# A change to a kernel

A Trainium2 kernel in raw Bass. Each change is traced through the code before it is run; then its result is given, and at the end why.

## The inputs

From the reference program:

~~~python
kernel_name = 'mk_decoder_postln_d2_seqx_r8_8c6f00'
~~~

The reference program's inputs, by name, type and shape:

~~~text
x: float32 [16, 56, 256]
ctx_2048: float32 [16, 1500, 256]
mask_BxS2_ff1: float32 [16, 1500]
mask_1xSxS2_ff0: float32 [1, 56, 1500]
L0_attn_ln_gamma: float32 [256]
L0_attn_ln_beta: float32 [256]
L0_attn_W_in: float32 [768, 256]
L0_attn_b_in: float32 [768]
L0_attn_short_w: float32 [768, 3]
L0_attn_short_b: float32 [768]
L0_attn_k: float32 [256, 512]
L0_attn_conv_bias: float32 [256]
L0_attn_W_out: float32 [256, 256]
L0_attn_b_out: float32 [256]
L0_xattn_Wq: float32 [256, 256]
L0_xattn_bq: float32 [256]
L0_xattn_Wk: float32 [256, 256]
L0_xattn_bk: float32 [256]
L0_xattn_Wv: float32 [256, 256]
L0_xattn_bv: float32 [256]
L0_xattn_Wqf: float32 [64, 16]
L0_xattn_Wkf: float32 [64, 16]
L0_xattn_Wo: float32 [256, 256]
L0_xattn_bo: float32 [256]
L0_ffn_wg: float32 [8, 256]
L0_ffn_w1: float32 [8, 256, 352]
L0_ffn_w2: float32 [8, 176, 256]
L1_attn_w_q: float32 [256, 256]
L1_attn_w_k: float32 [256, 256]
L1_attn_w_v: float32 [256, 256]
L1_attn_w_o: float32 [256, 256]
L1_xattn_Wq: float32 [256, 2048]
L1_xattn_bq: float32 [2048]
L1_xattn_Wk: float32 [256, 512]
L1_xattn_bk: float32 [512]
L1_xattn_Wv: float32 [256, 512]
L1_xattn_bv: float32 [512]
L1_xattn_Wo: float32 [2048, 256]
L1_xattn_qn_w: float32 [128]
L1_xattn_kn_w: float32 [128]
L1_ffn_gate_w: float32 [16, 256]
L1_ffn_w_gate: float32 [16, 176, 256]
L1_ffn_w_up: float32 [16, 176, 256]
L1_ffn_w_down: float32 [16, 256, 176]
~~~

## The kernel

This version passes the check below. Parts that the changes do not touch are left out, as marked.

~~~python
from contextlib import ExitStack
import concourse.bass as bass
from concourse import mybir
F32 = mybir.dt.float32
BF16 = mybir.dt.bfloat16
ALU = mybir.AluOpType
ACT = mybir.ActivationFunctionType
AX = mybir.AxisListType
P = 128
B = 16
S = 56
SP = 64
# ... lines 13 to 19 left out
for _name, _n in (("gamma", 2), ("beta", 2), ("b_in", 6), ("short_w", 18), ("short_b", 6), ("conv_bias", 2),
                  ("filt", 64), ("bq0", 2), ("bk0", 2), ("bq1", 16), ("bk1", 4), ("bv1", 4), ("qn", 1), ("kn", 1)):
# ... lines 22 to 25 left out
    def __init__(self, eng, sem, base=0):
        self.eng, self.sem, self.base, self.n = eng, sem, base, 0
# ... lines 28 to 36 left out
class Env:
# ... lines 38 to 52 left out
        self.ps = ctx.enter_context(nc.psum_tensor("ps", [P, 8, 512], F32))
    def sb(self, ctx, name, shape, dt):
        return ctx.enter_context(self.nc.sbuf_tensor(name, shape, dt))
    def sem(self, name):
        self.stage_sems.append(self.nc.alloc_semaphore(name))
        return self.stage_sems[-1]
# ... lines 59 to 62 left out
    def col(self, name, i=0):
        at = COLS[name] + i
        return self.cols[:, at:at + 1]
# ... lines 66 to 118 left out
def long_conv_layer(env):
    nc, dram, ps = env.nc, env.dram, env.ps
# ... lines 121 to 124 left out
    with ExitStack() as ctx:
# ... lines 126 to 208 left out
        def _(act):
            act.wait_ge(small_loaded, 32)
            for u in range(NT // 2):
                act.wait_ge(pre.t_ready, u + 1)
                for k in range(KD):
                    m = act.activation(env.x_chan[:, k, u * 2 * P:(u + 1) * 2 * P],
                                       ps[:, u % 2, k * 2 * P:(k + 1) * 2 * P], ACT.Identity,
                                       bias=env.col("beta", k), scale=env.col("gamma", k))
                m.then_inc(pre.chan_ready, 1)
            for i in range(2 * NE):
                e, h = i // 2, i % 2
                act.wait_ge(up_ps, i + 1)
                act.activation(up[:, e, 2 * SP + h * HALF:2 * SP + (h + 1) * HALF], ps[:, 2 + i % 6, :],
                               ACT.Identity, bias=env.col("b_in", e)).then_inc(up_ready, 1)
            for n, s in enumerate(order):
                act.activation(diag[:, n, :], env.ident[:, :], ACT.Copy,
                               scale=env.col("filt", TAPS + s % TAPS)).then_inc(diag_ready, 1)
# ... lines 226 to 233 left out
        def _(v):
# ... lines 235 to 239 left out
            def short_conv(e):
                v.wait_ge(up_ready, 2 * e + 2)
                c.link(v.tensor_scalar(tap[:, 0, :], up[:, e, 2 * SP:], env.col("short_w", 3 * e + 2),
                                       env.col("short_b", e), ALU.mult, ALU.add))
                c.link(v.scalar_tensor_tensor(tap[:, 1, :], up[:, e, SP:SP + TOK], env.col("short_w", 3 * e + 1),
                                              tap[:, 0, :], ALU.mult, ALU.add))
                c.link(v.scalar_tensor_tensor(uc[:, e, :], up[:, e, 0:TOK], env.col("short_w", 3 * e),
# ... lines 247 to 253 left out
            c.link(v.tensor_scalar(y[:, 0, :], uc[:, 4, :], env.col("conv_bias", 0), None, ALU.mult))
            for s in order:
                lo, hi = max(s, 0), min(B + s, B)
                c.link(v.scalar_tensor_tensor(shifted(y, 0, 0, lo, hi), shifted(uc, 4, s, lo, hi),
                                              env.col("filt", s % TAPS), shifted(y, 0, 0, lo, hi),
# ... lines 259 to 264 left out
            c.link(v.scalar_tensor_tensor(y[:, 1, :], uc[:, 5, :], env.col("conv_bias", 1), y[:, 1, :],
# ... lines 266 to 279 left out
NS = 1500
TT = 125
NTT = NS // TT
GT = 4
NG = NTT // GT
GN = GT * TT
# ... lines 286 to 289 left out
def context_state(env):
    nc, dram, ps = env.nc, env.dram, env.ps
    with ExitStack() as ctx:
# ... lines 293 to 301 left out
        kh = env.sb(ctx, "kh", [P, NG, 2, GN], BF16)
        kl = env.sb(ctx, "kl", [P, NG, 2, GN], BF16)
# ... lines 304 to 310 left out
        c_loaded = [env.sem(f"cs_c_loaded{g}") for g in range(NG)]
# ... lines 312 to 335 left out
        def _(sp):
# ... lines 337 to 341 left out
            with sp.Fori(0, B) as i:
                for g in range(NG):
                    sp.wait_ge(c_ready, i * NG + g + 1)
                    sp.dma_start(c32[:, :, g * GN:(g + 1) * GN],
                                 dram["ctx_t"][i, :, :, g * GN:(g + 1) * GN]).then_inc(c_loaded[g], 16)
        @block.gpsimd
        def _(pool):
            pool.sem_inc(c_ready, NG)
# ... lines 350 to 355 left out
            with pool.Fori(0, B) as i:
                for g in range(NG):
                    pool.wait_ge(c_hi, i * NG + g + 1)
                    at = slice(g * GN, (g + 1) * GN)
                    pool.tensor_tensor(cl[:, :, at], c32[:, :, at], ch[:, :, at], ALU.subtract).then_inc(c_ready, 1)
        @block.tensor
        def _(pe):
            cs = (ch, cl)
            def keys(i, g):
                pe.wait_ge(c_ready, i * NG + g + 1 + NG)
                for c in range(2):
                    pe.wait_ge(kt_ready, (i * NG + g + 1) * 2 + c - 1)
                    for n, (k, (a, b)) in enumerate((k, ab) for k in range(KD) for ab in THREE):
                        m = pe.matmul(ps[:, c, 0:GN], wk(a, k, c), cs[b][:, k, g * GN:(g + 1) * GN],
# ... lines 370 to 377 left out
            def features(i, t):
                g, j = t // GT, t % GT
                for c in range(2):
                    n = 2 * t + c
                    if j == 0:
                        pe.wait_ge(kt_ready, (i * NG + g + 1) * 2 + c + 1)
                    pe.wait_ge(f_ready, i * 2 * NTT + n + 1)
                    for q, (a, b) in enumerate(THREE):
                        m = pe.matmul(ps[0:TT, 3 + n % 3, :], (kh, kl)[a][:, g, c, j * TT:(j + 1) * TT], wf(b),
# ... lines 387 to 403 left out
            def batch(i, last):
                for t in range(NTT):
                    if t % GT == 0:
                        g = t // GT + 1
                        if g < NG:
# ... lines 409 to 423 left out
        def _(act):
            def keys(i, g):
                for c in range(2):
                    act.wait_ge(kt_ps, (i * NG + g) * 2 + c + 1)
                    act.activation(kh[:, g, c, :], ps[:, c, 0:GN], ACT.Identity,
                                   bias=env.col("bk0", c)).then_inc(kt_hi, 1)
            def context(i, g):
                act.wait_ge(c_loaded[g], 16 * (i + 1))
                at = slice(g * GN, (g + 1) * GN)
                act.activation(ch[:, :, at], c32[:, :, at], ACT.Copy).then_inc(c_hi, 1)
            def batch(i, last):
                for t in range(NTT):
                    if t % GT == 0:
                        g = t // GT + 1
                        if g < NG:
# ... lines 439 to 467 left out
        def _(v):
            def keys(i, g):
                for c in range(2):
                    v.wait_ge(kt_hi, (i * NG + g) * 2 + c + 1)
                    v.scalar_tensor_tensor(kl[:, g, c, :], ps[:, c, 0:GN], env.col("bk0", c), kh[:, g, c, :],
                                           ALU.add, ALU.subtract).then_inc(kt_ready, 1)
            def batch(i, last):
                for t in range(NTT):
                    if t % GT == 0:
                        g = t // GT + 1
                        if g < NG:
# ... lines 479 to 511 left out
def linear_query(env):
    nc, dram, ps = env.nc, env.dram, env.ps
    HALF = TOK // 2
    with ExitStack() as ctx:
# ... lines 516 to 591 left out
        def _(act):
            for i in range(4):
                act.wait_ge(q_ps, i + 1)
                act.activation(qt[:, i // 2, i % 2 * HALF:(i % 2 + 1) * HALF], ps[:, i, :], ACT.Identity,
                               bias=env.col("bq0", i // 2)).then_inc(q_ready, 1)
# ... lines 597 to 624 left out
        env.kvbd = env.sb(ctx, "kvbd", [P, B, NPAIR, KVW], F32)
# ... lines 626 to 629 left out
def experts(env, tag, E, TOPK, renorm, names):
    nc, dram, ps = env.nc, env.dram, env.ps
# ... lines 632 to 634 left out
    N = HB * S
# ... lines 636 to 654 left out
        before = env.sb(ctx, f"{tag}_before", [P, E, E], F32)
        rank = env.sb(ctx, f"{tag}_rank", [P, NT, E], F32)
        wt = env.sb(ctx, f"{tag}_wt", [P, NT, E], F32)
        sem = lambda n: env.sem(f"{tag}_{n}")
# ... lines 659 to 867 left out
def ternary_attention_stage(env):
    nc, dram, ps = env.nc, env.dram, env.ps
# ... lines 870 to 872 left out
    with ExitStack() as ctx:
# ... lines 874 to 892 left out
        sem = lambda n: env.sem(f"ta_{n}")
# ... lines 894 to 931 left out
        def _(pe):
# ... lines 933 to 961 left out
            def weigh(t):
                pe.wait_ge(e_ready, t + 1)
                for g in range(4):
                    if t:
                        pe.wait_ge(p_ready, (t - 1) * 4 + g + 1)
                    for n in range(4):
                        m = pe.transpose(ps[0:S, 2 + g, n * P:(n + 1) * P], sc[:, t % 2, 4 * g + n, :], env.ident[:, :])
                    m.then_inc(p_ps, 1)
                pe.wait_ge(p_ready, 4 * t + 4)
                if t >= 2:
                    pe.wait_ge(o_used, t - 1)
                for h in range(2):
                    for n in range(NH):
                        m = pe.matmul(ps[h * SP:(h + 1) * SP, 6 + t % 2, n * HD:(n + 1) * HD],
                                      pt[:, n, h * SP:(h + 1) * SP], val[0:S, 2 * t + h, n * HD:(n + 1) * HD],
                                      start=(n == 0), stop=(n == NH - 1), skip_group_check=True)
                m.then_inc(o_ps, 1)
            pe.wait_ge(val_ready, B)
            scores(0)
            for t in range(NT):
                if t + 1 < NT:
                    scores(t + 1)
                weigh(t)
# ... lines 985 to 1089 left out
        env.qbuf = env.sb(ctx, "qbuf", [P, B + 1, 2, GH * S], BF16)
# ... lines 1091 to 1093 left out
def grouped_queries(env):
    nc, dram, ps, qbuf = env.nc, env.dram, env.ps, env.qbuf
    HB = B // 2
    N = HB * S
# ... lines 1098 to 1100 left out
    with ExitStack() as ctx:
# ... lines 1102 to 1108 left out
        sq = env.sb(ctx, "gq_sq", [P, 2, N], F32)
# ... lines 1110 to 1113 left out
        sem = lambda n: env.sem(f"gq_{n}")
# ... lines 1115 to 1139 left out
        def _(pe):
            pe.wait_ge(split_ready, 2)
            for j in range(U + 2):
# ... lines 1143 to 1150 left out
                if 0 <= j - 1 < U:
# ... lines 1152 to 1155 left out
                    for t in range(4):
                        m = pe.matmul(ps[0:QT, 3 + i % 2, t:t + 1], sq[:, i % 2, t * QT:(t + 1) * QT],
# ... lines 1158 to 1162 left out
                    if i >= 2:
                        pe.wait_ge(q_done, i - 1)
                    pe.matmul(ps[:, 5 + i % 2, 0:N], env.ones[0:QT, :],
                              dg[:, i % 2, :, :].rearrange("p t q -> p (t q)"), start=True, stop=True).then_inc(rb_ps, 1)
        @block.scalar
        def _(act):
            act.wait_ge(loaded, 16)
            act.activation(wh[:, :, :], w[:, :, :], ACT.Copy).then_inc(w_hi, 1)
            for i in range(U):
                h = i // 2
                act.wait_ge(q_ps, i + 1)
                if i >= 4:
                    act.wait_ge(q_done, i - 3)
                if i >= 2:
                    act.wait_ge(ss_ps, i - 1)
                act.activation(q32[:, i % 4, :], ps[:, i % 3, 0:N], ACT.Identity, bias=env.col("bq1", h))
                act.activation(sq[:, i % 2, :], ps[:, i % 3, 0:N], ACT.Square, bias=env.col("bq1", h)).then_inc(q_copied, 1)
        @block.vector
        def _(v):
            c = Count(v, v_own)
            v.tensor_scalar(coef[:, :], env.col("qn"), env.col("kn"), GD ** -0.5, ALU.mult, ALU.mult)
            c.link(v.tensor_copy(xh[:, :, :], env.x_chan[:, :, :]))
            v.tensor_tensor(xl[:, :, :], env.x_chan[:, :, :], xh[:, :, :], ALU.subtract).then_inc(split_ready, 1)
            v.wait_ge(w_hi, 1)
            v.tensor_tensor(wl[:, :, :], w[:, :, :], wh[:, :, :], ALU.subtract).then_inc(split_ready, 1)
            for j in range(U + 2):
                if j < U:
                    v.wait_ge(ss_ps, j + 1)
                    if j >= 2:
                        v.wait_ge(rs_ready, j - 1)
                    v.tensor_scalar(var[:, j % 2, :], ps[0:QT, 3 + j % 2, 0:4], 1.0 / GD, 1e-6,
                                    ALU.mult, ALU.add).then_inc(var_ready, 1)
                if j >= 2:
                    i = j - 2
                    h, f = i // 2, i % 2
                    v.wait_ge(rb_ps, i + 1)
                    c.link(v.scalar_tensor_tensor(qn[:, i % 2, :], q32[:, i % 4, :], coef[:, 0:1], ps[:, 5 + i % 2, 0:N],
                                                  ALU.mult, ALU.mult))
                    hi, lo = (qbuf[:, 1 + f * HB:1 + (f + 1) * HB, part, h * S:(h + 1) * S] for part in range(2))
                    src = qn[:, i % 2, :].rearrange("p (b s) -> p b s", s=S)
                    c.link(v.tensor_copy(hi, src))
                    v.tensor_tensor(lo, src, hi, ALU.subtract).then_inc(q_done, 1)
                if j < U:
                    v.wait_ge(rs_ready, j + 1)
                    v.tensor_tensor(dg[:, j % 2, :, :], bcast(env.ident[0:QT, 0:QT], 1, 4),
                                    bcast(rs[:, j % 2, :], 2, QT), ALU.mult).then_inc(dg_ready, 1)
def grouped_context(env):
    nc, dram, ps, qbuf = env.nc, env.dram, env.ps, env.qbuf
    CH = 3
    CT = NTT // CH
    BANK = (0, 1, 7)
    with ExitStack() as ctx:
        c32 = env.sb(ctx, "gc_c32", [P, KD, NS], F32)
        ch = env.sb(ctx, "gc_ch", [P, KD, NS], BF16)
        cl = env.sb(ctx, "gc_cl", [P, KD, NS], BF16)
        wh = env.sb(ctx, "gc_wh", [P, 2, KD, GKV * GD], BF16)
        wl = env.sb(ctx, "gc_wl", [P, 2, KD, GKV * GD], BF16)
        mask = env.sb(ctx, "gc_mask", [TT, NTT, S], F32)
        kh = env.sb(ctx, "gc_kh", [P, 2, NS], BF16)
        kl = env.sb(ctx, "gc_kl", [P, 2, NS], BF16)
        vb = env.sb(ctx, "gc_vb", [TT, GKV, NTT, VW], BF16)
        s = env.sb(ctx, "gc_s", [TT, 2, NTT, QN], F32)
        ph = env.sb(ctx, "gc_ph", [TT, 2, NTT, QN], BF16)
        pl = env.sb(ctx, "gc_pl", [TT, 2, NTT, QN], BF16)
        kvar = env.sb(ctx, "gc_kvar", [TT, 2, NTT], F32)
        rk = env.sb(ctx, "gc_rk", [TT, 2, NTT], F32)
        mt = env.sb(ctx, "gc_mt", [HQ, 2], F32)
        dg = env.sb(ctx, "gc_dg", [HQ, 2, HQ], F32)
        ro = env.sb(ctx, "gc_ro", [HQ, 2], F32)
        orow = env.sb(ctx, "gc_orow", [HQ, 2, GD], F32)
        sql = env.sb(ctx, "gc_sql", [P, NS], BF16)
        one16 = env.sb(ctx, "gc_one16", [P, 1], BF16)
        sqh = env.z[:, 4:, :].rearrange("p t d -> p (t d)")[:, 0:NS // 2].bitcast(BF16)
        sq = env.x_chan[:, :, :].rearrange("p k n -> p (k n)")[:, 0:NS]
        m4 = env.z[0:TT, 0:4, :].rearrange("p t d -> p (t d)")[:, 0:GT * QN].rearrange("p (t q) -> p t q", q=QN)
        sem = lambda n: env.sem(f"gc_{n}")
        w_loaded, w_hi, w_ready = sem("w_loaded"), sem("w_hi"), sem("w_ready")
        ones_ready = sem("ones_ready")
        c_loaded = [sem(f"c_loaded{g}") for g in range(NG)]
        c_hi = sem("c_hi")
# ... lines 1243 to 1248 stand in the diff
        var_ready = sem("var_ready")
        rk_ready = sem("rk_ready")
        v_ps, v_hi, v_ready = sem("v_ps"), sem("v_hi"), sem("v_ready")
        s_ps = sem("s_ps")
        s_used = sem("s_used")
        v_own = sem("v_own")
        mx_ready = sem("mx_ready")
        mt_ps = sem("mt_ps")
        dg_ready = sem("dg_ready")
        mb_ps = sem("mb_ps")
        d_ready = sem("d_ready")
        e_ready = sem("e_ready")
        p_hi, p_ready = sem("p_hi"), sem("p_ready")
        pv_ps = sem("pv_ps")
        ro_ready = sem("ro_ready")
        o_ready = sem("o_ready")
        ot_ps, ot_ready = sem("ot_ps"), sem("ot_ready")
        block = ctx.enter_context(nc.Block())
        def run(step):
            step(None, None, (0, 0))
            step(None, (0, 0), (0, 1))
            def batch(b, last):
                unit = lambda n: (b + n // GKV, n % GKV) if n < GKV or not last else None
                for k in range(GKV):
                    step(unit(k), unit(k + 1), unit(k + 2))
            return batch
        def units(eng, step):
            batch = run(step)
            with eng.Fori(0, B - 1) as b:
                batch(b, False)
            batch(B - 1, True)
        def number(unit):
            return unit[0] * GKV + unit[1]
        def renews(unit):
            if unit is None or unit[1] < GKV - 1 or (isinstance(unit[0], int) and unit[0] == B - 1):
                return None
            return unit[0] + 1
        @block.sync
        def _(sp):
            for n, name in enumerate(("wk1", "wv1")):
                sp.dma_start(c32[:, :, n * 512:(n + 1) * 512],
                             dram[name].rearrange("(k p) e -> p k e", p=P)).then_inc(w_loaded, 16)
            sp.dma_start(mask[:, :, :], dram["mask_t"]).then_inc(w_loaded, 16)
            sp.wait_ge(w_ready, 2)
            with sp.Fori(0, B) as b:
                for g in range(NG):
                    sp.wait_ge(c_ready, b * NG + g + 1)
                    sp.dma_start(c32[:, :, g * GN:(g + 1) * GN],
                                 dram["ctx_t"][b, :, :, g * GN:(g + 1) * GN]).then_inc(c_loaded[g], 16)
        def group(g):
            return slice(g * GN, (g + 1) * GN)
        @block.gpsimd
        def _(pool):
            pool.sem_inc(c_ready, NG)
            pool.memset(one16[:, :], 1.0)
            pool.memset(vb[:, :, :, 128:130], 1.0).then_inc(ones_ready, 1)
            pool.wait_ge(w_hi, 2)
            for n in range(2):
                pool.tensor_tensor(wl[:, n, :, :], c32[:, :, n * 512:(n + 1) * 512], wh[:, n, :, :],
                                   ALU.subtract).then_inc(w_ready, 1)
            def context(b, g):
                pool.wait_ge(c_hi, b * NG + g + 1)
                pool.tensor_tensor(cl[:, :, group(g)], c32[:, :, group(g)], ch[:, :, group(g)],
                                   ALU.subtract).then_inc(c_ready, 1)
            def low(unit, n):
                at = slice(n * CT, (n + 1) * CT)
                pool.wait_ge(p_hi, number(unit) * CH + n + 1)
                h = unit[1] % 2
                pool.tensor_tensor(pl[:, h, at, :], s[:, h, at, :], ph[:, h, at, :], ALU.subtract).then_inc(p_ready, 1)
            def step(w, s_, p):
                if renews(s_) is not None:
                    context(renews(s_), 1)
# ... lines 1321 to 1327 stand in the diff
                    pool.tensor_tensor(rk[:, p[1] % 2, :], kvar[:, p[1] % 2, :], env.minus_half[0:TT, 0:NTT],
                                       ALU.pow).then_inc(rk_ready, 1)
                if s_:
                    for n in range(CH):
                        low(s_, n)
                if renews(p) is not None:
                    context(renews(p), 0)
            for g in range(NG):
                context(0, g)
            units(pool, step)
        @block.tensor
        def _(pe):
            cs = (ch, cl)
            def keys(p, g):
                b, k = p
                if k == 0:
                    pe.wait_ge(c_ready, b * NG + g + 1 + NG)
                pe.wait_ge(v_ready, number(p) * NG + g + 1)
                for n, (c, (p1, p2)) in enumerate((c, ab) for c in range(KD) for ab in THREE):
                    m = pe.matmul(ps[:, BANK[g], 0:GN], (wh, wl)[p1][:, 0, c, k * GD:(k + 1) * GD],
                                  cs[p2][:, c, group(g)], start=(n == 0), stop=(n == 5))
                m.then_inc(k_ps, 1)
            def squares(p, g):
                pe.wait_ge(sq_ready, number(p) * NG + g + 1)
                for t in range(g * GT, (g + 1) * GT):
                    for part in (sqh, sql):
                        m = pe.matmul(ps[0:TT, 4, QN + t:QN + t + 1], part[:, t * TT:(t + 1) * TT], one16[:, :],
                                      start=(part is sqh), stop=(part is sql))
                if g == NG - 1:
                    m.then_inc(ss_ps, 1)
            def values(p, g):
                pe.wait_ge(k_ready, number(p) * NG + g + 1)
                for t in range(GT):
                    at = slice((g * GT + t) * TT, (g * GT + t + 1) * TT)
                    for n, (c, (p1, p2)) in enumerate((c, ab) for c in range(KD) for ab in THREE):
                        m = pe.matmul(ps[0:TT, BANK[g], t * GD:(t + 1) * GD], cs[p1][:, c, at],
                                      (wh, wl)[p2][:, 1, c, p[1] * GD:(p[1] + 1) * GD],
                                      start=(n == 0), stop=(n == 5))
                m.then_inc(v_ps, 1)
            def scores(unit, g):
                b, k = unit
                u = number(unit)
                if g == 0:
                    pe.wait_ge(k_ready, (u + 1) * NG)
                for t in range(g * GT, (g + 1) * GT):
                    if t % 2 == 0:
                        pe.wait_ge(s_used, u * (NTT // 2) + t // 2 + 1)
                    o = t % 2 * QN
                    for n, (p1, p2) in enumerate(THREE):
                        m = pe.matmul(ps[0:TT, 2 + t // 2 % 2, o:o + QN], (kh, kl)[p1][:, k % 2, t * TT:(t + 1) * TT],
                                      qbuf[:, b + 1, p2, k * QN:(k + 1) * QN], start=(n == 0), stop=(n == 2))
                    if t % 2:
                        m.then_inc(s_ps, 1)
            def weigh(w, n):
                k, u = w[1], number(w)
                if n == 0:
                    pe.wait_ge(v_ready, (u + 2) * NG)
                    pe.wait_ge(o_ready, u + 1)
                pe.wait_ge(p_ready, u * CH + n + 1)
                for t in range(n * CT, (n + 1) * CT):
                    for f in range(2):
                        for i, (p, lo, cols) in enumerate(((ph, 0, 129), (ph, 130, 128), (pl, 0, 129))):
                            m = pe.matmul(ps[0:HQ, 6, f * 130:f * 130 + cols], p[:, k % 2, t, f * HQ:(f + 1) * HQ],
                                          vb[:, k, t, lo:lo + cols], start=(t == 0 and f == 0 and i == 0),
                                          stop=(t == NTT - 1), skip_group_check=True)
                if n == CH - 1:
                    m.then_inc(pv_ps, 1)
            def maxima(unit):
                u = number(unit)
                pe.wait_ge(mx_ready, u + 1)
                if not (isinstance(u, int) and u == 0):
                    pe.wait_ge(d_ready, u * CH)
                for f in range(2):
                    m = pe.transpose(ps[0:HQ, 5, f * TT:(f + 1) * TT], m4[:, 0, f * HQ:(f + 1) * HQ],
                                     env.ident[0:TT, 0:TT])
                m.then_inc(mt_ps, 1)
            def spread(unit):
                pe.wait_ge(dg_ready, number(unit) + 1)
                pe.matmul(ps[0:TT, 5, 2 * TT:2 * TT + QN], env.ones[0:HQ, 0:TT],
                          dg[:, :, :].rearrange("p f q -> p (f q)"), start=True, stop=True).then_inc(mb_ps, 1)
            def turn(w, p):
                u = number(w)
                pe.wait_ge(o_ready, u + 2)
                if p:
                    pe.wait_ge(var_ready, number(p) + 1)
                for f in range(2):
                    m = pe.transpose(ps[:, 4, f * HQ:(f + 1) * HQ], orow[:, f, :], env.ident[0:HQ, 0:HQ])
                m.then_inc(ot_ps, 1)
            def step(w, s_, p):
                if s_:
                    scores(s_, 0)
                    scores(s_, 1)
                    values(s_, 1)
                    scores(s_, 2)
                if p:
                    keys(p, 0)
                if s_:
                    values(s_, 2)
                if p:
                    keys(p, 1)
                    if w:
# ... lines 1429 to 1449 stand in the diff
                if w:
                    if not p:
                        pe.wait_ge(ot_ready, number(w) + 1)
                    turn(w, p)
            pe.wait_ge(w_ready, 2)
            pe.wait_ge(ones_ready, 1)
            units(pe, step)
        @block.scalar
        def _(act):
            act.sem_inc(ot_ready, 1)
            act.sem_inc(o_ready, 1)
            act.wait_ge(w_loaded, 48)
            for n in range(2):
                act.activation(wh[:, n, :, :], c32[:, :, n * 512:(n + 1) * 512], ACT.Copy).then_inc(w_hi, 1)
            def context(b, g):
                act.wait_ge(c_loaded[g], 16 * (b + 1))
# ... lines 1466 to 1474 stand in the diff
                               ps[0:TT, BANK[g], :].rearrange("p (t d) -> p t d", t=GT), ACT.Copy).then_inc(v_hi, 1)
            def exps(unit, n):
                at = slice(n * CT, (n + 1) * CT)
                act.wait_ge(d_ready, number(unit) * CH + n + 1)
                act.activation(s[:, unit[1] % 2, at, :], s[:, unit[1] % 2, at, :], ACT.Exp).then_inc(e_ready, 1)
            def high(unit, n):
                at = slice(n * CT, (n + 1) * CT)
                act.wait_ge(e_ready, number(unit) * CH + n + 1)
                act.activation(ph[:, unit[1] % 2, at, :], s[:, unit[1] % 2, at, :], ACT.Copy).then_inc(p_hi, 1)
            def step(w, s_, p):
                def rest(g):
                    if s_:
                        values(s_, g)
                        if renews(s_) is not None:
                            context(renews(s_), g)
                rest(1)
                if p:
                    keys(p, 0)
                rest(2)
                if p:
                    keys(p, 1)
                    keys(p, 2)
                if s_:
                    for n in range(CH - 1):
                        exps(s_, n)
                        high(s_, n)
                if w:
                    act.wait_ge(pv_ps, number(w) + 1)
                    act.wait_ge(ro_ready, number(w) + 1)
                    for f in range(2):
                        m = act.activation(orow[:, f, :], ps[0:HQ, 6, f * 130:f * 130 + GD], ACT.Copy,
                                           scale=ro[:, f:f + 1])
                    m.then_inc(o_ready, 1)
                if s_:
                    exps(s_, CH - 1)
                    high(s_, CH - 1)
                if p:
                    values(p, 0)
                    if renews(p) is not None:
                        context(renews(p), 0)
                if w:
                    b, k = w
                    act.wait_ge(ot_ps, number(w) + 1)
                    act.activation(qbuf[:, b, :, :].rearrange("p a n -> p (a n)").bitcast(F32)[:, k * QN:(k + 1) * QN],
                                   ps[:, 4, 0:QN], ACT.Identity, bias=env.col("bv1", k)).then_inc(ot_ready, 1)
            for g in range(NG):
                context(0, g)
            act.wait_ge(ones_ready, 1)
            units(act, step)
        @block.vector
        def _(v):
            v.sem_inc(s_used, 2)
            v.sem_inc(v_ready, NG)
            OWN = 4
            def keys(p, g):
                v.wait_ge(k_hi, number(p) * NG + g + 1)
                v.scalar_tensor_tensor(kl[:, p[1] % 2, group(g)], ps[:, BANK[g], 0:GN], env.col("bk1", p[1]),
                                       kh[:, p[1] % 2, group(g)], ALU.add, ALU.subtract).then_inc(k_ready, 1)
            def variance(p):
                v.wait_ge(ss_ps, number(p) + 1)
                v.tensor_scalar(kvar[:, p[1] % 2, :], ps[0:TT, 4, QN:QN + NTT], 1.0 / GD, 1e-6,
                                ALU.mult, ALU.add).then_inc(var_ready, 1)
            def values(p, g):
                v.wait_ge(v_hi, number(p) * NG + g + 1)
                at = slice(g * GT, (g + 1) * GT)
                v.tensor_tensor(vb[:, p[1], at, 130:VW], ps[0:TT, BANK[g], :].rearrange("p (t d) -> p t d", t=GT),
                                vb[:, p[1], at, 0:GD], ALU.subtract).then_inc(v_ready, 1)
            def scaled(unit, g):
                k, u = unit[1], number(unit)
                if g == 0:
                    v.wait_ge(rk_ready, u + 1)
                for t in range(g * GT, (g + 1) * GT):
                    if t % 2 == 0:
                        v.wait_ge(s_ps, u * (NTT // 2) + t // 2 + 1)
                    o = t % 2 * QN
                    m = v.scalar_tensor_tensor(s[:, k % 2, t, :].rearrange("p (a q) -> p a q", q=S),
                                               ps[0:TT, 2 + t // 2 % 2, o:o + QN].rearrange("p (a q) -> p a q", q=S),
                                               rk[:, k % 2, t:t + 1], bcast(mask[:, t, :], 1, GR), ALU.mult, ALU.add)
                    if t % 2:
                        m.then_inc(s_used, 1)
            def first_tiles(unit):
                k, u = unit[1], number(unit)
# ... lines 1557 to 1560 left out
            def tree(unit, c):
                k, u = unit[1], number(unit)
# ... lines 1563 to 1567 left out
            def peaks(unit, c):
                v.wait_ge(mt_ps, number(unit) + 1)
# ... lines 1570 to 1573 left out
            def difference(unit, n):
                at = slice(n * CT, (n + 1) * CT)
                v.wait_ge(mb_ps, number(unit) + 1)
                v.tensor_tensor(s[:, unit[1] % 2, at, :], s[:, unit[1] % 2, at, :],
                                bcast(ps[0:TT, 5, 2 * TT:2 * TT + QN], 1, CT), ALU.subtract).then_inc(d_ready, 1)
            def step(w, s_, p):
# ... lines 1580 to 1600 left out
                if w:
                    v.wait_ge(pv_ps, number(w) + 1)
# ... lines 1603 to 1606 left out
    nc, dram, ps = env.nc, env.dram, env.ps
# ... lines 1608 to 1613 left out
        sem = lambda n: env.sem(f"go_{n}")
# ... lines 1615 to 1663 left out
        env = Env(nc, ctx, dram, out)
# ... lines 1665 to 1668 left out
def _layouts(i):
# ... lines 1670 to 1684 left out
    NS = 1500
# ... lines 1686 to 1732 left out
~~~

## The check

Each version is built for the chip and then run in the instruction-level simulator with its race detector on. The run must end, and the outputs must be finite and agree with the reference within bounds. A version can fail by a data race, a semaphore race, a deadlock, NaN or inf, wrong values, a read of memory that it has not written, or a refusal by the build. The simulator fills memory that was never written with NaN and refuses most reads of bytes that still belong to an earlier tile. The race detector takes semaphore waits and drains, with what follows from them, as order. Queue order serves between TensorE's matmuls and transposes, except in the row-tile case below; on another engine it does not order a compute instruction's write after an earlier compute instruction's read, whatever the distance. It also counts as data races, when nothing orders them, two engines on one PSUM bank and 32-partition quadrant, reads included; two matmuls from different row tiles of one tiling mode into one bank and quadrant; and two Pool instructions in which different Q7 cores both read or both write the same 16 partitions, the cores being counted from each operand's start partition. A wait on an engine's compute instruction covers its earlier compute instructions. Most reads of SBUF or PSUM bytes last written under another tensor's name are refused, padding included.

## Change 1, to the kernel above

~~~diff
--- before.py
+++ after.py
@@ -1243,6 +1243,7 @@
         c_ready = sem("c_ready")
         k_ps = sem("k_ps")
         k_hi = sem("k_hi")
+        sq_hi = sem("sq_hi")
         sq_ready = sem("sq_ready")
         k_ready = sem("k_ready")
         ss_ps = sem("ss_ps")
@@ -1321,7 +1322,7 @@
                     context(renews(s_), 2)
                 if p:
                     for g in range(NG):
-                        pool.wait_ge(k_hi, number(p) * NG + g + 1)
+                        pool.wait_ge(sq_hi, number(p) * NG + g + 1)
                         pool.tensor_tensor(sql[:, group(g)], sq[:, group(g)], sqh[:, group(g)],
                                            ALU.subtract).then_inc(sq_ready, 1)
                     pool.wait_ge(var_ready, number(p) + 1)
@@ -1429,21 +1430,22 @@
                         pe.wait_ge(ot_ready, number(w) + 1)
                     if s_:
                         pe.wait_ge(var_ready, number(p))
-                    squares(p, 0)
                 if s_:
                     maxima(s_)
                 if p:
+                    squares(p, 0)
                     keys(p, 2)
                 if s_:
                     spread(s_)
+                if w:
+                    weigh(w, 0)
                 if p:
                     squares(p, 1)
                 if w:
-                    weigh(w, 0)
+                    weigh(w, 1)
                 if p:
                     squares(p, 2)
                 if w:
-                    weigh(w, 1)
                     weigh(w, 2)
                 if p:
                     values(p, 0)
@@ -1466,9 +1468,11 @@
                 act.activation(ch[:, :, group(g)], c32[:, :, group(g)], ACT.Copy).then_inc(c_hi, 1)
             def keys(p, g):
                 act.wait_ge(k_ps, number(p) * NG + g + 1)
-                act.activation(kh[:, p[1] % 2, group(g)], ps[:, BANK[g], 0:GN], ACT.Identity, bias=env.col("bk1", p[1]))
+                act.activation(kh[:, p[1] % 2, group(g)], ps[:, BANK[g], 0:GN], ACT.Identity,
+                               bias=env.col("bk1", p[1])).then_inc(k_hi, 1)
                 act.activation(sqh[:, group(g)], ps[:, BANK[g], 0:GN], ACT.Square, bias=env.col("bk1", p[1]))
-                act.activation(sq[:, group(g)], ps[:, BANK[g], 0:GN], ACT.Square, bias=env.col("bk1", p[1])).then_inc(k_hi, 1)
+                act.activation(sq[:, group(g)], ps[:, BANK[g], 0:GN], ACT.Square,
+                               bias=env.col("bk1", p[1])).then_inc(sq_hi, 1)
             def values(p, g):
                 act.wait_ge(v_ps, number(p) * NG + g + 1)
                 act.activation(vb[:, p[1], g * GT:(g + 1) * GT, 0:GD],
~~~

### Trace

1. The hunks, all in `grouped_context`:
- Hunk 1 adds the semaphore `sq_hi`.
- Hunk 2 makes Pool's `sql = sq - sqh` wait on `sq_hi` instead of `k_hi`.
- Hunk 3 reorders TensorE's `step`: `squares(p, 0)` moves after `maxima(s_)`; `weigh(w, 0)` moves before `squares(p, 1)`; `weigh(w, 1)` moves before `squares(p, 2)`. Banks 4, 5 and 6 are involved.
- Hunk 4 moves `k_hi` from ScalarE's third activation in `keys` to the first (writes `kh`). The third (writes `sq`) now increments `sq_hi`. All three read `ps[:, BANK[g], 0:GN]`.

2. Semaphore counts. `k_hi` and `sq_hi` each rise by 1 per `keys(p, g)`, from ScalarE alone. Pool waits `sq_hi >= number(p) * NG + g + 1`, with NTT = 12, GT = 4, NG = 3: values 1, 2, 3 for unit (0,0), 4, 5, 6 for (0,1), 19, 20, 21 for a unit numbered 6, and 3n+1..3n+3 for the last unit n. These are the values `k_hi` had at the same point. The wait on the third activation covers the second, so both `sq` and `sqh` are written before Pool reads them. Hunk 2 is sound. The overwrite of `sq` and `sqh` by the next unit keeps its old path through `sq_ready`, which `squares(p, g)` still waits for within the step of `p`.

3. Who else waits on `k_hi`? VectorE:
`v.wait_ge(k_hi, number(p) * NG + g + 1)` followed by
`v.scalar_tensor_tensor(kl[...], ps[:, BANK[g], 0:GN], env.col("bk1", p[1]), kh[...], ALU.add, ALU.subtract).then_inc(k_ready, 1)`.
Its need for `kh` is still met, since `k_hi` fires when `kh` is written. It also reads PSUM bank `BANK[g]` on all 128 partitions.

4. First trip: `step(None, None, (0, 0))`, g = 0, `BANK[0]` = 0. TensorE finishes six matmuls into bank 0, `k_ps` = 1. ScalarE reads bank 0 into `kh`, `k_hi` = 1. VectorE's wait for 1 passes and it reads `ps[:, 0, 0:500]`. ScalarE still has two reads of `ps[:, 0, 0:500]` to do: the `Square` into `sqh` and the `Square` into `sq`. Does anything order VectorE's read against them? VectorE waits only on `k_hi`, which now fires before both. ScalarE has no wait between its three activations, so none on `k_ready`. Before the change the increment sat on the third activation, so VectorE began after all three. That order is gone.

5. Is read against read a fault? The Trainium skill, "PSUM — Partial Sum Buffer", states that two engines on the same bank and 32-partition quadrant at once collide, a ScalarE read with a VectorE read included, and that colliding readers mostly receive wrong data. The check counts two engines on one bank and quadrant as a data race, reads included. Here both cover all four quadrants of bank 0. The pair is unordered on every schedule, and repeats for g = 1 (bank 1) and g = 2 (bank 7), in every later unit too. This is a data race.

6. A second effect of the same move. TensorE's `values(p, g)` waits `k_ready >= number(p) * NG + g + 1` and then overwrites `ps[0:TT, BANK[g], ...]`. `k_ready` formerly implied all three ScalarE reads; now it implies only the first. For g = 0, `values(p, 0)` follows `squares(p, 2)`, which waited `sq_ready` = 3n+3, behind `sq_hi` = 3n+3. For g = 1 and 2, `values(s_, g)` runs in the next step, later still. Those waits restore the order, so the overwrite is safe.

7. The reorder and deadlock. `squares(p, 0)` needs `sq_ready` from Pool, which needs `sq_hi` from ScalarE's `keys(p, 0)`, which needs `k_ps` from an earlier `keys(p, 0)` on TensorE. Moving it later adds no cycle. `maxima(s_)` now precedes it and needs `mx_ready` from VectorE; the VectorE `step` body is left out, but `maxima` now has fewer waits in front of it. `weigh(w, 0)` needs `v_ready >= (u + 2) * NG`, from `values(w, 2)` of the previous step, `o_ready >= u + 1`, from the previous step, and `p_ready >= u * CH + 1`, from Pool's `low` of the previous step. `weigh(w, 1)` needs `u * CH + 2`, from that same step. None depends on `squares(p, 1)` or `squares(p, 2)`, so no cycle arises.

8. Bank 4 and accumulation. The waits on `ot_ready` and `var_ready` stay in place ahead of all three `squares`, so bank 4 remains guarded against ScalarE's and VectorE's reads. `squares` starts groups in bank 4 and `weigh` accumulates in bank 6; a start flag clears bits only in its own bank, so the interleaving leaves the sums intact. `ss_ps` still comes from the last matmul of g = 2.

9. One fault stands: VectorE's read of `ps[:, BANK[g], 0:GN]` is no longer ordered after ScalarE's two `Square` reads of that bank. It appears in the first `keys` of the stage and does not depend on the schedule. No deadlock, semaphore fault or illegal operand precedes it. The forecast is a data race on PSUM bank 0.

Verdict before the run: it fails with a data race (chance of passing: 4 in 100).

### Result

The version failed with a data race.

~~~text
PsumBankConflict: PSUM bank conflict (core 0): DVE READ(ps) and the earlier Activation READ(ps) both use PSUM bank 0, partitions 0-31, and nothing orders them: the earlier instruction is Activation instruction #1033 and engine DVE is only synchronized with Activation instructions through #1031.
Prior Instruction I-9038 : ACT Activation out=[dt.float32@x_chan_set:[[2048, 128], [1, 500]]] in=[dt.float32@ps_set:[[4096, 128], [1, 500]], dt.float32@cols_set+120:[[130, 128], [1, 1]], 1, 0] func=ActivationFunctionType.Square  update:S[gc_sq_hi]++1
Current Instruction I-9428 : DVE TensorScalarPtr wait:S[gc_k_hi]>=1 out=[dt.bfloat16@gc_kl_set:[[3000, 128], [1, 500]]] in=[dt.float32@ps_set:[[4096, 128], [1, 500]], dt.float32@cols_set+120:[[130, 128], [1, 1]], dt.bfloat16@gc_kh_set:[[3000, 128], [1, 500]]] op0=AluOpType.add reverse0=False op1=AluOpType.subtract reverse1=False apply_transpose=False is_tensor_scalar_addr=False is_scalar_tensor_tensor=True is_tensor_tensor_scan=False negate_second_output=False  update:S[gc_k_ready]++1
~~~

## Trying a fix

Steps 4 and 5 found this fault: Activation #1033 is the `Square` into `sq` that raises `gc_sq_hi`, while DVE's `gc_k_hi` wait covers only #1031, the `kh` write. Putting `kh` last lets `k_hi` cover all three reads and keeps Pool's separate `sq_hi`.

~~~diff
--- before.py
+++ after.py
@@ -1469,9 +1469,9 @@
             def keys(p, g):
                 act.wait_ge(k_ps, number(p) * NG + g + 1)
-                act.activation(kh[:, p[1] % 2, group(g)], ps[:, BANK[g], 0:GN], ACT.Identity,
-                               bias=env.col("bk1", p[1])).then_inc(k_hi, 1)
                 act.activation(sqh[:, group(g)], ps[:, BANK[g], 0:GN], ACT.Square, bias=env.col("bk1", p[1]))
                 act.activation(sq[:, group(g)], ps[:, BANK[g], 0:GN], ACT.Square,
                                bias=env.col("bk1", p[1])).then_inc(sq_hi, 1)
+                act.activation(kh[:, p[1] % 2, group(g)], ps[:, BANK[g], 0:GN], ACT.Identity,
+                               bias=env.col("bk1", p[1])).then_inc(k_hi, 1)
             def values(p, g):
                 act.wait_ge(v_ps, number(p) * NG + g + 1)
~~~

VectorE's `k_hi` wait now follows all three ScalarE reads of the bank, for every `g`, and `k_ready` again protects `values`. Pool's `sq_hi` wait still covers `sqh` and `sq`. No count or allocation changes. The remaining risk is a fault in the TensorE reorder that the first message hid, or in VectorE lines left out; the printed waits show none, so a pass is likely. Chance of passing: 90 in 100.

The patched version passed the check.

The pass confirms that no race on the bank is left and that the TensorE reorder runs together with `sq_hi`; no hunk was tested alone, and the patched version was not run on a chip. The patch cures the fault, since VectorE's read now waits for all of ScalarE's. It gives up the change's early `k_hi`: VectorE can no longer start `kl` while the `Square` reads remain.

## Why change 1 failed

The rule that decides it: two engines may not use one PSUM bank and 32-partition quadrant unordered, reads included. The check counts it as a race, and the Trainium skill, "PSUM — Partial Sum Buffer", reports wrong data from colliding reads, so on a chip the results can be wrong when the two reads overlap in time. Before the change, `k_hi` on the last of the three activations protected VectorE's read.

The trace in hindsight. Steps 4 and 5 decided it, and they hold: `k_hi` fires before both `Square` reads, and VectorE waits on nothing else there. Step 7 rested in part on VectorE's left-out `step` body, and said so. The patched version keeps the TensorE reorder and the `sq_hi` wait, so in the simulator its pass settles what step 7 left open and bears out step 8: no deadlock and no wrong sums from the interleaving. It does not test step 6, because with `kh` written last `k_ready` again implies all three ScalarE reads.

To carry over. When a semaphore increment moves to an earlier instruction of an engine, list every waiter on that semaphore and check whether one on another engine reads or writes a PSUM bank and quadrant that the first engine's later instructions still read or write, with nothing else to order the two.
